# A change to a kernel

A Trainium2 kernel in Tile. Each change is traced through the code before it is run; then its result is given, and at the end why.

## The inputs

From the reference program:

~~~python
kernel_name = 'mk_xattn_ffn_d2_seqx_r4_1a9d7b'
~~~

The reference program's inputs, by name, type and shape:

~~~text
x: float32 [4, 512, 512]
ctx_1024: float32 [4, 512, 256]
L0_xattn_in_proj_w: float32 [512, 256]
L0_xattn_conv_w: float32 [512, 4]
L0_xattn_conv_b: float32 [512]
L0_xattn_x_proj_w: float32 [48, 512]
L0_xattn_dt_proj_w: float32 [512, 16]
L0_xattn_dt_proj_b: float32 [512]
L0_xattn_A_log: float32 [512, 16]
L0_xattn_D: float32 [512]
L0_ffn_gate_weight: float32 [64, 512]
L0_ffn_gate_up_proj: float32 [64, 384, 512]
L0_ffn_down_proj: float32 [64, 512, 192]
L0_ffn_similarity: float32 [64, 64]
L1_xattn_Wq: float32 [512, 2048]
L1_xattn_Wk: float32 [256, 2048]
L1_xattn_Wv: float32 [256, 2048]
L1_xattn_Wo: float32 [2048, 512]
L1_xattn_gq: float32 [128]
L1_xattn_gk: float32 [128]
L1_ffn_w1: float32 [2048, 512]
L1_ffn_w2: float32 [512, 2048]
~~~

## The kernel

This version passes the check below. Parts that the changes do not touch are left out, as marked.

~~~python
from contextlib import ExitStack
import concourse.bass as bass
import concourse.tile as tile
from concourse import mybir
from concourse._compat import with_exitstack
from concourse.masks import make_identity
F32 = mybir.dt.float32
F16 = mybir.dt.float16
BF16 = mybir.dt.bfloat16
I16 = mybir.dt.int16
I32 = mybir.dt.int32
U32 = mybir.dt.uint32
# ... lines 13 to 17 left out
P = 128
B, S, DM = 4, 512, 512
NT = B * S // P
NC = DM // P
CTX = 256
EPS = 1e-5
DS, DC, DR = 16, 4, 16
NG = 4
E, TOPK, SEL, FI = 64, 8, 4, 192
THRESH = 0.5
FL = FI - P
ROOMS = ((352, 2), (328, 4), (312, 8), (300, 12), (292, 16), (284, 24), (276, 30), (268, 36),
         (264, 40), (256, 46), (248, 54), (240, 58), (232, E))
THREE = 40
LESS = [(m - less, end) for (m, end), less in zip(ROOMS, [m for m, _ in ROOMS[1:]] + [0])]
ROOM = [next(m for m, end in ROOMS if i < end) for i in range(E)]
BASE = [2 * i + min(i, THREE) for i in range(E + 1)]
ROWS = [sum(ROOM[:i]) for i in range(E + 1)]
NB = BASE[E]
# ... lines 37 to 43 stand in the diff
class Common:
    def __init__(self, tc, pool):
        nc = tc.nc
        self.tc, self.nc, self.pool = tc, nc, pool
        self.ident = pool.tile([P, P], F32, name="ident")
        make_identity(nc, self.ident)
        self.ones = pool.tile([P, P], F32, name="ones")
        nc.vector.memset(self.ones, 1.0)
        self.half = pool.tile([P, 1], F32, name="mhalf")
        nc.vector.memset(self.half, -0.5)
    def gains(self, w):
        nc, pool = self.nc, self.pool
        g = pool.tile([HD, 2], F32, name="gains")
        nc.gpsimd.dma_start(g[:, 0:1], w["gq"])
        nc.gpsimd.dma_start(g[:, 1:2], w["gk"])
        self.gkq = pool.tile([HD, 1], F32, name="gkq")
        nc.gpsimd.tensor_tensor(self.gkq, g[:, 0:1], g[:, 1:2], ALU.mult)
        nc.gpsimd.tensor_scalar(self.gkq, self.gkq, HD ** -0.5, None, ALU.mult)
def rsqrt(nc, pool, out, v, tag):
    shape = list(out.shape)
    r = pool.tile(shape, F32, name=f"rs_r_{tag}", tag=f"rs_r_{tag}")
    t = pool.tile(shape, F32, name=f"rs_t_{tag}", tag=f"rs_t_{tag}")
    nc.scalar.activation(t, v, AF.Sqrt)
    nc.vector.reciprocal(r, t)
    nc.vector.tensor_tensor(t, r, r, ALU.mult)
    nc.vector.tensor_tensor(t, t, v, ALU.mult)
    nc.vector.tensor_scalar(t, t, -0.5, 1.5, ALU.mult, ALU.add)
    nc.vector.tensor_tensor(out, r, t, ALU.mult)
def layernorm_stats(nc, pool, xs, tag):
    n = len(xs)
    mv = pool.tile([P, n, 2], F32, name=f"mv_{tag}", tag=f"mv_{tag}")
    for i, x in enumerate(xs):
# ... lines 76 to 81 left out
    rsqrt(nc, pool, rstd, ve, tag)
    return mv, rstd
class Plan:
    def __init__(self):
        self.steps, self.count, self.now = [], 0, 0
    def at(self, time, f, *a):
        self.steps.append((time, self.count, f, a))
# ... lines 89 to 95 left out
class Stats:
    def __init__(self, cm, x_all, pool, work):
        self.cm, self.x_all, self.work = cm, x_all, work
        self.all = [pool.tile([P, 2, 4], F32, name=f"s_all{i}") for i in range(NT // 2)]
        self.rstd, self.nmr = ([t[:, :, k] for t in self.all] for k in (2, 3))
    def pair(self, i):
        nc = self.cm.nc
        mv, rstd, nmr = self.all[i], self.rstd[i], self.nmr[i]
        for t in range(2):
            st = self.work.tile([P, 6], F32, name="s_st")
            nc.vector.bn_stats(st, self.x_all[:, 2 * i + t, :])
# ... lines 107 to 112 left out
class Gate:
    W = E + SEL
    def __init__(self, cm, x_all, w, dr, const, work, rows, turned, psum, stats):
        self.cm, self.x_all, self.dr, self.stats = cm, x_all, dr, stats
# ... lines 117 to 120 left out
        self.four = const.tile([P, TOPK], F32, name="four")
        nc.vector.memset(self.four, 2.0)
        self.s = {}
    def norm(self, t):
        nc = self.nc
        n, i = divmod(t, 2)
        xn = self.s[t] = self.rows.tile([P, DM], F32, name="g_xn")
        nc.scalar.activation(xn, self.x_all[:, t, :], AF.Identity,
                             bias=self.stats.nmr[n][:, i:i + 1],
                             scale=self.stats.rstd[n][:, i:i + 1])
        nc.sync.dma_start(self.dr["xn"][t * P:(t + 1) * P, :], xn)
    def turn(self, t):
# ... lines 133 to 175 left out
def ssm_phase(ctx, cm, x_all, w, kv, router_stats):
    tc, nc = cm.tc, cm.nc
    pool = {n: ctx.enter_context(tc.tile_pool(name=f"a_p{n}", bufs=n)) for n in (1, 2, 3, 4, 5, 6)}
    cp = ctx.enter_context(tc.tile_pool(name="a_const", bufs=1))
    small = ctx.enter_context(tc.tile_pool(name="a_small", bufs=2))
    dp = ctx.enter_context(tc.tile_pool(name="a_dram", bufs=1, space=DRAM))
    ps = ctx.enter_context(tc.tile_pool(name="a_ps", bufs=1, space=PSUM))
    py = ctx.enter_context(tc.tile_pool(name="a_py", bufs=1, space=PSUM))
    pda = ctx.enter_context(tc.tile_pool(name="a_pda", bufs=2, space=PSUM))
    KC = CTX // P
    NP = DS // 2
# ... lines 187 to 217 left out
    for at, rows_ in ((slice(0, DR), slice(0, DR)), (slice(R // 2, R), slice(DR, DR + 2 * DS))):
# ... lines 219 to 252 left out
            nc.tensor.matmul(pin, winT[:, k, c * P:(c + 1) * P], s["ctx"][:, k, DC - 1:],
                             start=k == 0, stop=k == KC - 1)
    def take_conv_0(c):
# ... lines 256 to 261 left out
        nc.scalar.activation(u, pin, AF.Identity, bias=vecs["conv_b"][:, c:c + 1],
                             scale=vecs["conv_w"][:, c, DC - 1:])
# ... lines 264 to 274 left out
    def fold(c):
        t = wsc[c] = pool[3].tile([P, DC, CTX], F32, name="wsc", tag="dBu" if c < 3 else "hc")
        for j in range(DC):
            scale = vecs["conv_w"][:, c, j:j + 1]
# ... lines 279 to 315 left out
    def silu_gz(b):
        s = st[b]
        for c in range(NC):
            gz = pool[5].tile([P, S], F32, name="gz")
            nc.scalar.activation(gz, x_all[:, b * NC + c, :], AF.Silu, bias=s["nmr"][:, c:c + 1],
                                 scale=s["rstd"][:, c:c + 1])
# ... lines 322 to 332 left out
        for name, row in (("bb", g * NG), ("cb", DS + g * NG)):
# ... lines 334 to 373 left out
    def load_wv(n):
        g = n // (S // P) % (H // HG)
        cols = slice(g * HG * HD, (g + 1) * HG * HD)
# ... lines 377 to 381 left out
        at = slice(DC - 1 + kc * P, DC - 1 + (kc + 1) * P)
        for k in range(KC):
            nc.tensor.matmul(pv, st[b]["ctx"][:, k, at], Wv[:, k, :], start=k == 0,
                             stop=k == KC - 1)
# ... lines 386 to 399 left out
    def decays(q, early=False):
        if q < len(seq) and q not in dAs:
# ... lines 402 to 404 left out
            for j in range(2):
                n = 2 * i + j
                nc.scalar.activation(dAs[q][:, j, :], st[b]["delta"][c], AF.Exp,
                                     scale=negA[:, c, n:n + 1])
# ... lines 409 to 435 left out
    def direct(b, c):
        st[b]["Du"] = pool[1].tile([P, S], F32, name="Du")
        nc.scalar.activation(st[b]["Du"], st[b]["u"][c], AF.Copy, scale=vecs["D"][:, c:c + 1])
# ... lines 439 to 449 left out
        t = pool[1].tile([P, NC, P], F32, name="yg")
# ... lines 451 to 497 left out
    keys = Keys(cm, w, kv, cm.k_small, lambda n: pool[1].tile([P, S], F32, name=f"k_{n}",
                                                              tag={"sq": "e", "kT": "wt"}[n]),
                key_bank, lambda b: (st[b]["ctx"], DC - 1))
# ... lines 501 to 577 left out
    for q, (b, c, i) in enumerate(seq):
# ... lines 579 to 584 left out
        if i == 3:
            direct(b, c)
# ... lines 587 to 594 left out
        late = 6 if c == NC - 1 or q < NP else 1
        if i == late + 1:
# ... lines 597 to 599 left out
        if i == late:
# ... lines 601 to 629 left out
def moe_phase(ctx, cm, x_all, w, kv, dr, router_stats, out):
    tc, nc = cm.tc, cm.nc
    keep = ctx.enter_context(tc.tile_pool(name="b_keep", bufs=1))
    dp = ctx.enter_context(tc.tile_pool(name="b_dram", bufs=1, space=DRAM))
    y_dram = dp.tile([ROWS[E], DM], F32, name="y_dram")
    z_dram = dp.tile([NOV * P, DM], F32, name="z_dram")
    r = dict(wk=keep.tile([P, NT, TOPK], F32, name="wk"),
             pos=keep.tile([P, NT, TOPK], I32, name="pos"),
# ... lines 638 to 642 left out
    tern = Ternary(cm, keep, w)
    late = ctx.enter_context(tc.tile_pool(name="b_late", bufs=1))
    with ExitStack() as es:
        more = es.enter_context(tc.tile_pool(name="b_more", bufs=1))
        keys = Keys(cm, w, kv, cm.k_small, None, None, None)
        with tc.manual_schedule(), tc.tile_pool(name="e_w", bufs=4) as wp:
            ex = Experts(cm, w, dr, y_dram, r, wp)
            route(cm, x_all, w, dr, router_stats, r, more, late, keys, ex)
            ctx_k = ex.run(tern, more, late, keys, kv)
        many = nc.values_load(r["many"][0:1, 0:1], min_val=0, max_val=NOV)
# ... lines 653 to 659 stand in the diff
    for t in range(NT):
        for k in range(TOPK):
            combine_slot(cm, gp, x_all, y_dram, wk, pos, t, k)
def combine_slot(cm, pool, x_all, y_dram, wk, pos, t, k):
    nc = cm.nc
    yg = gather(nc, pool, "yg", DM, y_dram[:, :], pos[:, t, k:k + 1])
    nc.vector.scalar_tensor_tensor(x_all[:, t, :], yg, wk[:, t, k:k + 1], x_all[:, t, :],
                                   ALU.mult, ALU.add)
@with_exitstack
def route(ctx, cm, x_all, w, dr, router_stats, r, more, late, keys, ex):
    tc, nc = cm.tc, cm.nc
    cp = ctx.enter_context(tc.tile_pool(name="r_const", bufs=1))
    p2 = ctx.enter_context(tc.tile_pool(name="r_p2", bufs=2))
    p3 = ctx.enter_context(tc.tile_pool(name="r_p3", bufs=3))
    ps = ctx.enter_context(tc.tile_pool(name="r_ps", bufs=1, space=PSUM))
    pt2 = ctx.enter_context(tc.tile_pool(name="r_pt", bufs=2, space=PSUM))
# ... lines 676 to 678 left out
    LOW, SL = 11, TOPK
# ... lines 680 to 683 left out
    def iota(shape, name, pattern, mult=0, dtype=I32, long=False):
        t = late.tile(shape, dtype, name=name, tag="hq") if long else cp.tile(shape, dtype, name=name)
        gp.iota(t, pattern=pattern, base=0, channel_multiplier=mult)
        return t
    def cast(t, name, dtype=F32):
        f = c[name] = cp.tile(list(t.shape), dtype, name=name)
# ... lines 690 to 700 left out
    def made(name, shape, pattern, mult=0, dtype=F32):
# ... lines 702 to 715 left out
    router = Gate(cm, x_all, w, dr, cp, p2, p3, pt2, pl1, router_stats)
    nc.sync.dma_start(sim, w["similarity"])
    k_ctx = cp.tile([P, CTX // P, S], F32, name="k_ctx")
    heads = list(range(H // 2, H))
    banks = dict(pk="k", kpss="k")
    def load_keys():
        nc.sync.dma_start(k_ctx, w["ctxT"][:, S:2 * S].rearrange("(k p) s -> p k s", p=P))
        keys.load(H // 2, H, late, "hid")
    keys.row = lambda n: cp.tile([P, S], F32, name=f"k_{n}")
    keys.psum = lambda shape, name: pl1.tile(shape, F32, name=name, tag=banks[name])
    keys.ctx = lambda b: (k_ctx, 0)
    def some_key(pk="k", kpss="g_plT"):
        banks.update(pk=pk, kpss=kpss)
        keys.task(1, heads.pop(0))
    m48 = r["m48"] = more.tile([P, NT, 2, E], F16, name="m48")
    mT = late.tile([E, NT, P], F16, name="mT", tag="Th")
# ... lines 732 to 734 left out
    def count(t):
# ... lines 736 to 739 left out
        h, i = divmod(t, HALF)
# ... lines 741 to 807 left out
        at = slice(h * HALF, (h + 1) * HALF)
# ... lines 809 to 815 left out
        at = slice(h * HALF, (h + 1) * HALF)
        v = p2.tile([P, HALF, TOPK], I32, name="v")
        vec.tensor_scalar(v, top[:, at, :], -1.0, None, ALU.add)
        for out, op, by in ((col, ALU.arith_shift_right, 7), (lin, ALU.bitwise_and, P - 1)):
# ... lines 820 to 833 left out
        act.activation(ot, ol, AF.Copy, scale=c["tok"][:, t:t + 1])
        c["ot", t], c["ob", t] = ot, ob
    def tokens(t):
        if t == 0:
            c["list"] = pt2.tile([P, 3 * E], F32, name="plist", tag="pt")
# ... lines 839 to 853 left out
        ks = cp.tile([E, E], F32, name="keys")
# ... lines 855 to 858 left out
        c["at"] = cp.tile([E, E], F16, name="at")
        vec.tensor_scalar(c["at"], c["e"][0:E, :], place, None, ALU.is_equal)
# ... lines 861 to 866 left out
    def to_places():
# ... lines 868 to 874 left out
        pk = ps.tile([P, 3, E], F32, name="ptok", tag="big1")
# ... lines 876 to 884 left out
    made("bias", [1, HALF, E], [[0, HALF], [1 << LOW, E]], 0, BF16)
# ... lines 886 to 897 left out
    for t in range(2):
        ahead("norm", t)
        ahead("turn", t)
# ... lines 901 to 903 left out
    for t in range(0, NT, 2):
        ahead("turn", t + 2)
# ... lines 906 to 910 left out
        ahead("turn", t + 3)
# ... lines 912 to 961 left out
    plan.run()
    assert not heads
class Keys:
    KC = CTX // P
    KB = S // P
    def __init__(self, cm, w, kv, small, row, psum, ctx, direct=None):
        self.cm, self.nc, self.w, self.kv = cm, cm.nc, w, kv
        self.small, self.row, self.psum, self.ctx, self.direct = small, row, psum, ctx, direct
# ... lines 970 to 976 stand in the diff
                                   self.w["Wk"][:, cols].rearrange("(k p) e -> p k e", p=P))
        for h in range(h0, h1):
            self.wk[h] = t[:, :, (h - h0) * HD:(h - h0 + 1) * HD]
    def task(self, b, h):
        ctx, at = self.ctx(b)
        pk = self.psum([HD, S], "pk")
        for k in range(self.KC):
            self.nc.tensor.matmul(pk, self.wk[h][:, k, :], ctx[:, k, at:at + S], start=k == 0,
                                  stop=k == self.KC - 1)
        self.pk = b, h, pk
    def evict(self):
# ... lines 988 to 997 stand in the diff
            return
        i, sq = self.sq
        pss = self.psum([P, self.KB], "kpss")
        for j in range(self.KB):
            self.nc.tensor.matmul(pss[:, j:j + 1], sq[:, j * P:(j + 1) * P], self.cm.ones[:, 0:1],
                                  start=True, stop=True)
        self.sq, self.pss = None, (i, pss)
    def take(self):
        if self.pss is None:
            return
        i, pss = self.pss
# ... lines 1009 to 1015 stand in the diff
        self.pss = None
def gather(nc, pool, name, width, table, index):
    n = index.shape[0]
    t = pool.tile([P, width], F32, name=name)
    nc.gpsimd.indirect_dma_start(out=t[0:n, :], out_offset=None, in_=table,
                                 in_offset=bass.IndirectOffsetOnAxis(ap=index, axis=0))
    return t
class Expert:
    def __init__(self, cm, wp, sp, yp, ps, pg, po, w, xn_dram):
        self.cm, self.nc = cm, cm.nc
        self.wp, self.sp, self.yp, self.ps, self.pg, self.po = wp, sp, yp, ps, pg, po
        self.w, self.xn_dram = w, xn_dram
    def load(self, widx, toks):
        s = {}
        self.load_rows(s, toks)
        self.load_weights(s, widx)
        return s
    def load_rows(self, s, toks):
        s["n"] = [t.shape[0] for t in toks]
        s["xg"] = [gather(self.nc, self.wp, f"xg{min(j, 1)}", DM, self.xn_dram[:, :], t)
                   for j, t in enumerate(toks)]
# ... lines 1037 to 1042 left out
    def turn_x(self, s, j):
# ... lines 1044 to 1075 left out
    def down(self, s, outs):
        nc, n, h, wd, W = self.nc, s["n"], s["h"], s["wd"], DM // 2
        rows = [slice(j * P, j * P + m) for j, m in enumerate(n)]
        halves = slice(0, FL), slice(FL, P)
        narrow = len(n) == 3 and n[2] <= P // 2
        wide = n[:2] if narrow else n
        pos = [self.po.tile([P, DM], F32, name="po") for _ in n]
        for j, m in enumerate(wide):
            nc.tensor.matmul(pos[j][0:m, :], h[:, 0, rows[j]], wd[:, 0, :], start=True, stop=False)
        if narrow:
            parts = [(pos[2][i * FL:i * FL + n[2], 0:W], slice(i * W, (i + 1) * W))
                     for i in range(2)]
            for out, at in parts:
                nc.tensor.matmul(out, h[:, 0, rows[2]], wd[:, 0, at], start=True, stop=False)
            for (out, at), half in zip(parts, halves):
                nc.tensor.matmul(out, h[half, 1, rows[2]], wd[half, 1, at], start=False, stop=True)
        for j, m in enumerate(wide):
            half = halves[j % 2]
            nc.tensor.matmul(pos[j][0:m, :], h[half, 1, rows[j]], wd[half, 1, :], start=False,
                             stop=True)
        for j, (m, out) in enumerate(zip(n, outs)):
            yo = self.yp.tile([P, DM], F32, name="yo")
            if narrow and j == 2:
                for (po, at), half, copy in zip(parts, halves,
# ... lines 1100 to 1103 left out
            else:
                (nc.scalar.copy if j == 1 else nc.vector.tensor_copy)(yo[0:m, :], pos[j][0:m, :])
                nc.sync.dma_start(out, yo[0:m, :])
class Experts:
    def __init__(self, cm, w, dr, y_dram, r, wp):
        self.cm, self.w, self.dr, self.y_dram, self.r, self.wp = cm, w, dr, y_dram, r, wp
# ... lines 1110 to 1119 left out
    def run(self, tern, more, late, keys, kv):
        with ExitStack() as es:
            return self.run_in(es, tern, more, late, keys, kv)
    def run_in(self, ctx, tern, more, late, keys, kv):
        cm, ex, st = self.cm, self.ex, self.st
        tc = cm.tc
        ex.sp = ctx.enter_context(tc.tile_pool(name="e_s", bufs=2))
        ex.yp = ctx.enter_context(tc.tile_pool(name="e_y", bufs=3))
        ex.ps = ctx.enter_context(tc.tile_pool(name="e_ps", bufs=2, space=PSUM))
        ex.pg = ctx.enter_context(tc.tile_pool(name="e_pg", bufs=3, space=PSUM))
        ex.po = ctx.enter_context(tc.tile_pool(name="e_po", bufs=3, space=PSUM))
        tp = ctx.enter_context(tc.tile_pool(name="e_t", bufs=2))
        kp = ctx.enter_context(tc.tile_pool(name="e_k", bufs=1))
        key_list, ctx_k = key_tasks(keys, self.w, kp, late, ex.ps)
        slots, norms = slot_tasks(cm, self.dr, kv, self.r, more, ex.ps)
        tasks = slots + tern.tasks(tp, ex.ps) + norms
# ... lines 1136 to 1140 left out
        for i in range(E + 2):
# ... lines 1142 to 1144 left out
            for m in range(3):
                if 1 <= i <= E:
                    ex.gate_up(st[i - 1], m)
                if i < E:
                    ex.turn_x(st[i], m)
            if i >= 2 and key_list:
                key_list.pop(0)()
            if i >= 2:
                ends = list(range(ROWS[i - 2], ROWS[i - 1], P)) + [ROWS[i - 1]]
                ex.down(st[i - 2], [self.y_dram[r0:r1, :] for r0, r1 in zip(ends, ends[1:])])
                while tasks and done < (i - 1) * many / QUOTA:
                    tasks.pop(0)()
                    done += 1
            keys.squares()
        assert not tasks and not key_list
# ... lines 1160 to 1188 stand in the diff
    vec, gp, act, pe = nc.vector, nc.gpsimd, nc.scalar, nc.tensor
    c = {}
    codes, chosen = r["codes"], r["chosen"]
    wt = r["weights"] = pool.tile([P, NT, E], F32, name="wt")
    tmp = pool.tile([P, NT, E], F32, name="slot_tmp")
    LOW = 11
    top = pool.tile([P, NT, TOPK], F32, name="slot_top")
    def rooms():
        place, room, nov = r["place"], r["room"], r["nov"]
        t = pool.tile([E, 1], F32, name="s_t")
        for n, (less, end) in enumerate(LESS):
            out = room if n == 0 else t
            vec.tensor_scalar(out, place, float(end), float(less), ALU.is_lt, ALU.mult)
# ... lines 1202 to 1207 left out
        first = c["first"] = pool.tile([E, 1], F32, name="s_first")
        for n, (less, end) in enumerate(LESS):
            out = first if n == 0 else t
            vec.tensor_scalar(out, place, float(end), float(less), ALU.min, ALU.mult)
            if n > 0:
                vec.tensor_tensor(first, first, t, ALU.add)
# ... lines 1214 to 1219 left out
        vec.tensor_tensor(first, first, e, ALU.subtract)
# ... lines 1221 to 1224 left out
    def row(name):
        d = pool.tile([E, E], F32, name="s_diag")
        vec.tensor_scalar(d, cm.ident[0:E, 0:E], c[name], None, ALU.mult)
        pp = ps.tile([P, E], F32, name="prow", tag="pt")
        pe.matmul(pp, cm.ones[0:E, :], d, start=True, stop=True)
        c[name] = pool.tile([P, E], F32, name=f"s_{name}_row")
        vec.tensor_copy(c[name], pp)
    def load():
        nc.sync.dma_start(wt, dr["z"][:, :, 0, 0:E].rearrange("t p e -> p t e"))
# ... lines 1234 to 1242 left out
    def remap(q):
        at = slice(q * NC, (q + 1) * NC)
# ... lines 1245 to 1253 left out
    def inside(n):
# ... lines 1255 to 1258 left out
        elif n == 2:
            vec.tensor_tensor(codes, codes, bmid(c["first"], NT), ALU.add)
# ... lines 1261 to 1265 left out
    def weight(k, n):
# ... lines 1267 to 1271 left out
        else:
            vec.tensor_reduce(r["wk"][:, :, k:k + 1], tmp, AX.X, ALU.add)
# ... lines 1274 to 1276 left out
        vec.tensor_tensor(r["wk"], r["wk"], f, ALU.mult)
        vec.tensor_scalar(f, top, -1.0, 0.0, ALU.add, ALU.max)
        vec.tensor_copy(r["pos"], f)
    KB = S // P
    late = {b * H + h for b, h in KEYS_LATE}
    cols = []
# ... lines 1283 to 1288 left out
    def key_norms(step):
        if step == 0:
            c["rk"] = pool.tile([P, n], F32, name="krk")
# ... lines 1292 to 1317 left out
def rest(ctx, cm, x_all, w, xn_dram, z_dram, r, many):
    tc, nc = cm.tc, cm.nc
    vec, gp = nc.vector, nc.gpsimd
    cp = ctx.enter_context(tc.tile_pool(name="o_const", bufs=1))
    p2 = ctx.enter_context(tc.tile_pool(name="o_p2", bufs=2))
    shape = [P, NT, TOPK]
    def iota(shape, name, pattern, mult=0, dtype=F32):
# ... lines 1325 to 1337 left out
    with tc.tile_pool(name="o_ps", bufs=1, space=PSUM) as ps:
# ... lines 1339 to 1366 left out
        ef, inner, over, wo, row = (cp.tile(shape, F32, name=f"o_{n}")
# ... lines 1368 to 1389 left out
        pos = cp.tile(shape, I32, name="o_pos")
# ... lines 1391 to 1393 left out
        parts = []
        for name, op, by in (("blk", ALU.arith_shift_right, 7), ("lin", ALU.bitwise_and, P - 1)):
# ... lines 1396 to 1401 left out
        for t in range(NT):
            for k in range(TOPK):
                ob = p2.tile([P, NOV], F16, name="o_ob")
                vec.tensor_scalar(ob, iota_b16, parts[0][:, t, k:k + 1], None, ALU.is_equal)
                ol = p2.tile([P, P], F16, name="o_ol")
                vec.tensor_scalar(ol, iota_p16, parts[1][:, t, k:k + 1], tokf[:, t:t + 1],
                                  ALU.is_equal, ALU.mult)
                nc.tensor.matmul(ptok, ol, ob, start=t == 0 and k == 0,
                                 stop=t == NT - 1 and k == TOPK - 1)
# ... lines 1411 to 1424 left out
    ps = ctx.enter_context(tc.tile_pool(name="o_eps", bufs=1, space=PSUM))
    pg = ctx.enter_context(tc.tile_pool(name="o_pg", bufs=3, space=PSUM))
    ex = Expert(cm, wp, wp, wp, ps, pg, ps, w, xn_dram)
    with tc.For_i(0, many, 1) as i:
        at = wp.tile([P, 2], I32, name="o_at")
        vec.tensor_copy(at[:, 0:1], tok[:, bass.ds(i, 1)])
        vec.tensor_copy(at[:, 1:2], widx[:, bass.ds(i, 1)])
        s = ex.load(at[:, 1:2], [at[:, 0:1]])
        ex.turn_x(s, 0)
# ... lines 1434 to 1436 left out
    combine(cm, x_all, z_dram, wo, pos)
class Ternary:
    def __init__(self, cm, keep, w):
        self.cm, self.w = cm, w
# ... lines 1441 to 1445 left out
    def tasks(self, pool, ps):
        cm, nc = self.cm, self.cm.nc
        L = NC * DH // (2 * NC)
        def load(n, c):
            t = pool.tile([P, L], F32, name="wf")
            if n == 0:
                nc.sync.dma_start(t, self.w["w1T"][c // 2 * P:(c // 2 + 1) * P,
                                                   c % 2 * L:(c % 2 + 1) * L])
            else:
                k = L // DM
                src = self.w["w2T"].rearrange("(k p) o -> p k o", p=P)
                nc.sync.dma_start(t.rearrange("p (k o) -> p k o", k=k),
                                  src[:, c * k:(c + 1) * k, :])
            return t
        loads = [(n, c) for n in range(2) for _ in range(2) for c in range(2 * NC)]
        ready = []
        def fetch():
            if loads:
                ready.append(load(*loads.pop(0)))
        def add(n, c):
            nc.vector.tensor_reduce(self.part[n][:, c:c + 1], ready.pop(0), AX.X, ALU.add,
                                    apply_absolute_value=True)
            fetch()
# ... lines 1469 to 1475 left out
        def round_(n, c):
# ... lines 1477 to 1479 left out
            nc.scalar.activation(self.out[n][:, c * L:(c + 1) * L], t, AF.Copy, bias=-MAGIC)
            fetch()
        nc.vector.tensor_copy(self.identb, cm.ident)
        calls = [(fetch,), (fetch,)]
        for n in range(2):
            calls += [(add, n, c) for c in range(2 * NC)] + [(mean, n)]
            calls += [(round_, n, c) for c in range(2 * NC)]
        return [lambda f=f, a=a: f(*a) for f, *a in calls]
def quantize(nc, out, t, scale):
# ... lines 1489 to 1495 stand in the diff
    pmm = ctx.enter_context(tc.tile_pool(name="c_pmm", bufs=3, space=PSUM))
    psc = ctx.enter_context(tc.tile_pool(name="c_psc", bufs=2, space=PSUM))
    ptr = ctx.enter_context(tc.tile_pool(name="c_ptr", bufs=2, space=PSUM))
    pav = ctx.enter_context(tc.tile_pool(name="c_pav", bufs=1, space=PSUM))
    W4 = HG * HD
    KB = S // P
    NG4 = H // HG
    half = pool[1].tile([P, HG], F32, name="half")
    nc.vector.memset(half, -0.5)
    groups = [(b, g) for b in range(B) for g in range(NG4)]
    heads = [(b, g, h) for b, g in groups for h in range(HG)]
    xnTs, st = {}, {}
    ks, vs, eTs, oTs, es = {}, {}, {}, {}, {}
    rows = [(t, k) for t in range(NT) for k in range(TOPK)]
    ygs = []
    def fetch(n, into=None):
        for _ in range(n):
            t, k = rows.pop(0)
            yg = pool[4].tile([P, DM], F32, name="yg") if into is None else into
            nc.gpsimd.indirect_dma_start(
                out=yg, out_offset=None, in_=y_dram[:, :],
                in_offset=bass.IndirectOffsetOnAxis(ap=pos[:, t, k:k + 1], axis=0))
            ygs.append((yg, t, k))
    def add(n):
        for _ in range(n):
            yg, t, k = ygs.pop(0)
            nc.vector.scalar_tensor_tensor(x_all[:, t, :], yg, wk[:, t, k:k + 1], x_all[:, t, :],
                                           ALU.mult, ALU.add)
    def stats(t, name):
        sts = small.tile([P, 6], F32, name=f"st_{name}")
        nc.vector.bn_stats(sts, x_all[:, t, :])
        mv = small.tile([P, 2], F32, name=f"mv_{name}")
        nc.vector.bn_aggr(mv, sts)
        ve = small.tile([P, 1], F32, name=f"ve_{name}")
        nc.gpsimd.tensor_scalar(ve, mv[:, 1:2], EPS, None, ALU.add)
        rstd = small.tile([P, 1], F32, name=f"rstd_{name}")
        nc.gpsimd.tensor_tensor(rstd, ve, half[:, 0:1], ALU.pow)
        st[name, t] = mv, rstd
    def normed(t, name):
        mv, rstd = st.pop((name, t))
        xn = st[name, t] = pool[1].tile([P, DM], F32, name=f"xn_{name}")
        nc.vector.tensor_scalar(xn, x_all[:, t, :], mv[:, 0:1], rstd, ALU.subtract, ALU.mult)
        return xn
    def turn_x(t):
# ... lines 1540 to 1545 left out
    def load_q(j):
# ... lines 1547 to 1552 left out
    def load_o(b, g):
        s = st[b, g]
        s["Wo"] = pool[2].tile([P, HG, DM], F32, name="Wo")
        nc.sync.dma_start(s["Wo"], w["Wo"][g * W4:(g + 1) * W4, :].rearrange("(h p) e -> p h e",
                                                                             p=P))
    def load_kv(n):
        if n < len(heads):
            b, g, h = heads[n]
            kT = pool[3].tile([HD, S], F32, name="kT")
            nc.sync.dma_start(kT, kv["k"][b, g * HG + h])
            rk = pool[2].tile([HD, S], F32, name="rk")
            first = (b * H + g * HG + h) * KB
            r = kv["r"][first:first + KB, :].rearrange("n p -> (n p)")
            nc.sync.dma_start(rk, r.unsqueeze(0).to_broadcast([HD, S]))
# ... lines 1567 to 1576 stand in the diff
        pq = pmm.tile([P, HG, HD], F32, name="pq", tag="pmm")
        for c in range(NC):
            nc.tensor.matmul(pq.rearrange("p h d -> p (h d)"), xnTs[b * NC + i][:, c, :],
                             s["Wq"][:, c, :], start=c == 0, stop=c == NC - 1)
        sq = pool[1].tile([P, HG, HD], F32, name="sq")
        nc.scalar.activation(sq, pq, AF.Square)
        s["q"] = pq, sq
    def norm_q(b, g):
        pq, sq = st[b, g]["q"]
        ms = small.tile([P, HG], F32, name="qms")
        nc.vector.tensor_reduce(ms, sq, AX.X, ALU.add)
        rq = small.tile([P, HG], F32, name="rq")
        nc.gpsimd.tensor_scalar(ms, ms, 1.0 / HD, EPS, ALU.mult, ALU.add)
        nc.gpsimd.tensor_tensor(rq, ms, half, ALU.pow)
        st[b, g]["q"] = pq, rq
    def scale_q(b, g):
        pq, rq = st[b, g]["q"]
        qn = st[b, g]["q"] = pool[1].tile([P, HG, HD], F32, name="qn")
        nc.vector.tensor_tensor(qn, pq, rq.unsqueeze(2).to_broadcast([P, HG, HD]), ALU.mult)
    def turn_q(b, g, i):
        s = st[b, g]
        if i == 0:
            s["qT"] = pool[2].tile([HD, HG, S], F32, name="qT")
        qn = s.pop("q")
        pt = ptr.tile([P, HG, P], F32, name="pqt", tag="pt")
        for h in range(HG):
            nc.tensor.transpose(pt[:, h, :], qn[:, h, :], cm.ident)
        nc.scalar.copy(s["qT"][:, :, i * P:(i + 1) * P], pt)
    def scores(n, i):
        b, g, h = heads[n]
        pscore = psc.tile([P, S], F32, name="psc")
        nc.tensor.matmul(pscore, st[b, g]["qT"][:, h, i * P:(i + 1) * P], ks[n],
                         start=True, stop=True)
        mx = small.tile([P, 1], F32, name="mx")
        nc.vector.tensor_reduce(mx, pscore, AX.X, ALU.max, negate=True)
        e = pool[3].tile([P, S], F32, name="e")
        tot = small.tile([P, 1], F32, name="tot")
        nc.scalar.activation(e, pscore, AF.Exp, bias=mx, accum_out=tot)
        es[n, i] = e, tot
    def weights(n, i):
# ... lines 1617 to 1619 left out
    def turn(n, i):
        if i == 0:
            eTs[n] = pool[1].tile([P, KB, S], F32, name="eT")
        e, _ = es.pop((n, i))
        pt = ptr.tile([P, KB, P], F32, name="pet", tag="pt")
        for kc in range(KB):
            nc.tensor.transpose(pt[:, kc, :], e[:, kc * P:(kc + 1) * P], cm.ident)
        nc.scalar.copy(eTs[n][:, :, i * P:(i + 1) * P], pt)
    def values(n):
        po = pav.tile([HD, S], F32, name="po")
        eT, v = eTs.pop(n), vs.pop(n)
        for kc in range(KB):
            nc.tensor.matmul(po, v[:, kc, :], eT[:, kc, :], start=kc == 0, stop=kc == KB - 1)
        oTs[n] = pool[7].tile([HD, S], F32, name="oT")
        nc.scalar.copy(oTs[n], po)
    def project(j, i, pool=pmm, tag="pmm"):
        b, g = groups[j]
        px = pool.tile([P, DM], F32, name="px", tag=tag)
        for h in range(HG):
            nc.tensor.matmul(px, oTs[j * HG + h][:, i * P:(i + 1) * P], st[b, g]["Wo"][:, h, :],
                             start=h == 0, stop=h == HG - 1)
        st["px", i] = px
    def take_projected(j, i):
        xv = x_all[:, groups[j][0] * NC + i, :]
# ... lines 1644 to 1646 left out
    w1 = tern.out[0].rearrange("p (c o) -> p c o", c=NC)
    w2 = tern.out[1].rearrange("p (k o) -> p k o", k=NH)
    ff = {}
    def scales(mx, wm, name):
        nc.vector.tensor_scalar(mx, mx, EPS, None, ALU.max)
        sc = small.tile([P, 1], F32, name=f"sc{name}")
        nc.vector.reciprocal(sc, mx)
        nc.vector.tensor_scalar(sc, sc, 127.0, None, ALU.mult)
        de = small.tile([P, 1], F32, name=f"de{name}")
        nc.vector.tensor_scalar(de, mx, 1.0 / 127.0, wm, ALU.mult, ALU.mult)
        return sc, de
    def turn_b(qT, q, n, name):
        pt = ptr.tile([P, n, P], BF16, name=f"pt{name}", tag="pt")
        for c in range(n):
            nc.tensor.transpose(pt[:, c, :], q[:, c * P:(c + 1) * P], tern.identb)
# ... lines 1662 to 1667 left out
    def ffn_xq(t):
        sc, de = ff.pop(t)
        xq = pool[1].tile([P, DM], BF16, name="xq")
        quantize(nc, xq, st.pop(("d", t)), sc)
        ff[t] = de, xq
    def ffn_xT(t):
        de, xq = ff.pop(t)
        xT = pool[1].tile([P, NC, P], BF16, name="Tx")
        turn_b(xT, xq, NC, "x")
        ff[t] = de, xT
    def ffn_up(t, half):
        if half == 0:
            de, xT = ff.pop(t)
            turn = t >= NT - NC and t % 2
            hid = (pool[1] if turn else late).tile([P, DH], F32, name="hid",
# ... lines 1683 to 1686 left out
        hid = ff[t][0]
# ... lines 1688 to 1693 left out
    def ffn_max(t, n):
        hid, hmx = ff[t]
        nc.vector.tensor_reduce(hmx[:, n:n + 1], hid[:, n * CH:(n + 1) * CH], AX.X, ALU.max,
                                apply_absolute_value=True)
    def ffn_h(t):
        hid, hmx = ff.pop(t)
        mx = small.tile([P, 1], F32, name="mxb")
        nc.vector.tensor_reduce(mx, hmx, AX.X, ALU.max)
        turn = t >= NT - NC and t % 2
        hq = (pool[2] if turn else late).tile([P, DH], BF16, name="hq", tag="qT" if turn else "hq")
        ff[t] = hid, hq, *scales(mx, tern.mean[1], "b")
    def ffn_hq(t, n):
        hid, hq, sc, de = ff[t]
        at = slice(n * CH, (n + 1) * CH)
        quantize(nc, hq[:, at], hid[:, at], sc)
    def ffn_hT(t, n):
        hid, hq, sc, de = ff[t]
        if n == 0:
            ff["hT"] = late.tile([P, NH, P], BF16, name="Th")
        turn_b(ff["hT"][:, n * 8:(n + 1) * 8, :], hq[:, n * 8 * P:(n + 1) * 8 * P], 8, "h")
# ... lines 1714 to 1719 left out
    def ffn_y(t):
        *_, de = ff.pop(t)
        po = ff.pop(("po", t))
        y = ff[t] = pool[1].tile([P, DM], F32, name="y", tag="sq" if t >= NT - NC else "xn_d")
        nc.vector.scalar_tensor_tensor(y, po, de, x_all[:, t, :], ALU.mult, ALU.add)
    def store(t):
        nc.sync.dma_start(out[t * P:(t + 1) * P, :], ff.pop(t))
    front, back = {}, {}
    def put(where, u, f, *a):
        where.setdefault(u, []).append((f, *a))
    last = len(groups) - 1
    for n, (b, g, h) in enumerate(heads):
        j = n // HG
        u = n * KB
        if j < last and j > 0:
            after = groups[j + 1]
            put(front, u + 1, queries, *after, h)
            put(back, u + 2, norm_q, *after)
            put(back, u + 3, scale_q, *after)
            put(front, u + 4, turn_q, *after, h)
        if j > 0:
            put(front, u + 4, project, j - 1, h)
            put(back, u + 5, take_projected, j - 1, h)
        if h == 0:
            put(back, u, load_q, j + 2)
            put(back, u + 1, load_o, b, g)
        put(back, u + 3, load_kv, n + 3)
        put(back, u + 3, norm_k, n + 2)
        at = n % H
        if b + 1 < B:
            for k in range(3):
                if 0 <= 3 * (at - 2) + k < NC * TOPK:
                    put(back, u + k, add, 1)
            if 0 <= 3 * (at - 1) < NC * TOPK:
                put(back, u + 2, fetch, min(3, NC * TOPK - 3 * (at - 1)))
            if at >= 11 and at < 15:
                t = (b + 1) * NC + at - 11
                put(back, u + 1, stats, t, "c")
                put(back, u + 3, normed, t, "c")
                put(front, u + 4, turn_x, t)
        if b > 0 and h == 1:
            t = (b - 1) * NC + g
            put(back, u + 2, stats, t, "d")
            put(back, u + 4, ffn_x, t)
            put(back, u + 5, ffn_xq, t)
            put(front, u + 6, ffn_xT, t)
            put(front, u + 7, ffn_up, t, 0)
            put(front, u + 11, ffn_up, t, 1)
            for k, at in enumerate((8, 9, 12, 12)):
                put(back, u + at, ffn_max, t, k)
            put(back, u + 12, ffn_h, t)
            for k in range(4):
                put(back, u + 13 + k // 2, ffn_hq, t, k)
            put(front, u + 14, ffn_hT, t, 0)
            put(front, u + 15, ffn_hT, t, 1)
            put(front, u + 15, ffn_down, t, 0)
            put(front, u + 19, ffn_down, t, 1)
            put(back, u + 20, ffn_y, t)
            put(back, u + 21, store, t)
    def do(where, u):
        for f, *a in where.pop(u, []):
# ... lines 1781 to 1836 stand in the diff
        nc.scalar.copy(rows, pr)
        for b in (2, 3):
            at = (b * H + first) * KB
# ... lines 1840 to 1846 stand in the diff
        f(*a)
    load_q(2)
# ... lines 1849 to 1861 stand in the diff
            scores(n, i)
        if i == 2:
            values(n - 1)
        turn(*divmod(u - 2, KB))
        do(front, u)
        if n < len(heads):
            weights(*divmod(u - 1, KB))
        do(back, u)
        if u == len(heads) * KB:
            weights(*divmod(u - 1, KB))
    values(len(heads) - 1)
    for u in range(u + 1, u + 10):
        do(front, u)
        do(back, u)
    assert not front
    t0 = (B - 1) * NC
    def first(i):
# ... lines 1879 to 1882 left out
    for i in range(2):
        first(i)
# ... lines 1885 to 1887 left out
    for i in range(NC + 1):
# ... lines 1889 to 1913 left out
        if i + 2 < NC:
            first(i + 2)
@with_exitstack
def whole(ctx, tc, io):
    nc = tc.nc
    keep = ctx.enter_context(tc.tile_pool(name="keep", bufs=1))
    x_all = keep.tile([P, NT, DM], F32, name="x_all")
    cm = Common(tc, keep)
    dp = ctx.enter_context(tc.tile_pool(name="kv", bufs=1, space=DRAM))
    kv = dict(v=dp.tile([B, H // HG, P, S // P, HG * HD], F32, name="v_dram"),
              k=dp.tile([B, H, HD, S], F32, name="k_dram"),
              ms=dp.tile([P, B * H * (S // P)], F32, name="ms_dram"),
              r=dp.tile([B * H * (S // P), P], F32, name="r_dram"))
    dr = dict(xn=dp.tile([B * S, DM], F32, name="xn_dram"),
              z=dp.tile([NT, P, 3, Gate.W], F32, name="z_dram"))
    cm.k_small = ctx.enter_context(tc.tile_pool(name="k_small", bufs=2))
    stats = Stats(cm, x_all, keep, cm.k_small)
    with tc.manual_schedule():
        ssm_phase(cm, x_all, io, kv, stats)
    moe_phase(cm, x_all, io, kv, dr, stats, io["out"])
def kernel(**inputs):
# ... lines 1935 to 1942 left out
    cols = np.r_[0:FI, FI + P:2 * FI, FI:FI + P]
# ... lines 1944 to 1980 left out
~~~

## The check

Each version is built for the chip and then run in the instruction-level simulator with its race detector on. The run must end, and the outputs must be finite and agree with the reference within bounds. A version can fail by a data race, a semaphore race, a deadlock, NaN or inf, wrong values, a read of memory that it has not written, or a refusal by the build. The simulator fills memory that was never written with NaN and refuses most reads of bytes that still belong to an earlier tile. Tile gives a tile its slot at its first write; tiles of one tag take their slots in the order in which the code first writes them, while other ready work may be reordered; a deadlock over slots is found when the kernel is built.

## Change 1, to the kernel above

~~~diff
--- before.py
+++ after.py
@@ -37,7 +37,7 @@
 NOV = (B * S * TOPK - (ROOM[-1] - P + 1)) // P
 H, HD = 16, 128
 HG = 4
-KEYS_LATE = [(b, h) for b in (2, 3) for h in range(8, H)]
+KEYS_LATE = [(b, h) for b in (2, 3) for h in range(6, H)]
 DH = 2048
 RESET = 1e30
 MAGIC = 12582912.0
@@ -653,7 +653,7 @@
         with tc.If(many > 0):
             rest(cm, x_all, w, dr["xn"], z_dram, r, many)
     with tc.manual_schedule():
-        attend(cm, x_all, w, kv, y_dram, r["wk"], r["pos"], tern, late, ctx_k, keys.wk, out)
+        attend(cm, x_all, w, kv, y_dram, r["wk"], r["pos"], tern, late, ctx_k, keys, out)
 @with_exitstack
 def combine(ctx, cm, x_all, y_dram, wk, pos):
     gp = ctx.enter_context(cm.tc.tile_pool(name="b_comb", bufs=8))
@@ -970,7 +970,7 @@
         self.wk = {}
         self.pk = self.sq = self.pss = None
     def load(self, h0, h1, pool, tag):
-        t = pool.tile([P, self.KC, (h1 - h0) * HD], F32, name="k_w", tag=tag)
+        t = self.w_tile = pool.tile([P, self.KC, (h1 - h0) * HD], F32, name="k_w", tag=tag)
         for h in range(h0, h1, HG):
             cols = slice(h * HD, min(h + HG, h1) * HD)
             self.nc.sync.dma_start(t[:, :, cols.start - h0 * HD:cols.stop - h0 * HD],
@@ -988,10 +988,14 @@
         if self.pk is None:
             return
         b, h, pk = self.pk
-        sq, kT = self.row("sq"), self.row("kT")
+        sq, parts = self.row("sq"), self.row("kT")
+        if not isinstance(parts, list):
+            parts = [parts]
         self.nc.scalar.activation(sq, pk, AF.Square)
-        self.nc.scalar.activation(kT, pk, AF.Copy, scale=self.cm.gkq)
-        self.nc.sync.dma_start(self.kv["k"][b, h], kT)
+        for n, kT in enumerate(parts):
+            cols = slice(n * S // len(parts), (n + 1) * S // len(parts))
+            self.nc.scalar.activation(kT, pk[:, cols], AF.Copy, scale=self.cm.gkq)
+            self.nc.sync.dma_start(self.kv["k"][b, h, :, cols], kT)
         self.pk, self.sq = None, (b * H + h, sq)
     def squares(self):
         if self.sq is None:
@@ -1009,7 +1013,7 @@
         if self.direct is None:
             ms = self.small.tile([P, self.KB], F32, name="k_ms")
         else:
-            ms, self.direct = self.direct[:, 0:self.KB], self.direct[:, self.KB:]
+            ms = self.direct(*divmod(i, H))
         self.nc.scalar.activation(ms, pss, AF.Copy, bias=EPS, scale=1.0 / HD)
         if self.direct is None:
             self.nc.sync.dma_start(self.kv["ms"][:, i * self.KB:(i + 1) * self.KB], ms)
@@ -1160,29 +1164,23 @@
         return ctx_k
 def key_tasks(keys, w, pool, late, ps):
     nc = keys.nc
-    left = [(b, h) for b in (2, 3) for h in (6, 7)] + [(1, h) for h in range(3, H // 2)]
-    late_b = KEYS_LATE[0][0]
+    left = [(1, h) for h in range(3, H // 2)]
     ctx = {}
     keys.row = lambda n: pool.tile([P, S], F32, name=f"k_{n}")
     keys.psum = lambda shape, name: ps.tile(shape, F32, name=name, tag="pt")
     keys.ctx = lambda b: (ctx[b], 0)
-    def load(b0, h0, b, h):
-        if b != b0:
-            t = ctx[b] = late.tile([P, CTX // P, S], F32, name="k_ctx",
-                                   tag="hq" if b > late_b else "Th")
-            nc.sync.dma_start(t, w["ctxT"][:, b * S:(b + 1) * S].rearrange("(k p) s -> p k s",
-                                                                           p=P))
-        if h // (2 * HG) != h0 // (2 * HG):
-            h0 = h // (2 * HG) * 2 * HG
-            keys.load(h0, h0 + 2 * HG, late, "hid")
+    def load(b, tag):
+        ctx[b] = late.tile([P, CTX // P, S], F32, name="k_ctx", tag=tag)
+        nc.sync.dma_start(ctx[b], w["ctxT"][:, b * S:(b + 1) * S].rearrange("(k p) s -> p k s", p=P))
     def task(n):
         keys.task(*left[n])
         keys.evict()
-        if n + 1 < len(left):
-            load(*left[n], *left[n + 1])
-        else:
-            load(*left[n], late_b, KEYS_LATE[0][1])
-    load(-1, -1, *left[0])
+        if n + 1 == len(left):
+            load(2, "Th")
+            keys.load(H // 2, H, late, "hid")
+    load(1, "Th")
+    keys.load(0, H // 2, late, "hid")
+    load(3, "hq")
     return [lambda n=n: task(n) for n in range(len(left))], ctx
 def slot_tasks(cm, dr, kv, r, pool, ps):
     nc = cm.nc
@@ -1489,7 +1487,7 @@
     nc.vector.tensor_scalar(t, t, scale, MAGIC, ALU.mult, ALU.add)
     nc.gpsimd.tensor_scalar(out, t, -MAGIC, 1.0, ALU.add, ALU.mult)
 @with_exitstack
-def attend(ctx, cm, x_all, w, kv, y_dram, wk, pos, tern, late, ctx_k, wk_k, out):
+def attend(ctx, cm, x_all, w, kv, y_dram, wk, pos, tern, late, ctx_k, made, out):
     tc, nc = cm.tc, cm.nc
     pool = {n: ctx.enter_context(tc.tile_pool(name=f"c_p{n}", bufs=n)) for n in (1, 2, 3, 4, 7)}
     small = ctx.enter_context(tc.tile_pool(name="c_small", bufs=3))
@@ -1567,10 +1565,10 @@
             vs[n] = pool[4].tile([P, KB, HD], F32, name="v")
             nc.sync.dma_start(vs[n], kv["v"][b, g, :, :, h * HD:(h + 1) * HD])
             ks[n] = kT, rk
-    def norm_k(n):
+    def norm_k(n, engine=nc.gpsimd):
         if n < len(heads):
             kT, rk = ks[n]
-            nc.gpsimd.tensor_tensor(kT, kT, rk, ALU.mult)
+            engine.tensor_tensor(kT, kT, rk, ALU.mult)
             ks[n] = kT
     def queries(b, g, i):
         s = st[b, g]
@@ -1781,56 +1779,67 @@
             f(*a)
     n_ms = len(KEYS_LATE) * KB
     ms = pool[1].tile([P, n_ms], F32, name="k_ms")
+    first = KEYS_LATE[0][1]
     inside = [False]
+    def column(b, h):
+        n = ((b - 2) * (H - first) + h - first) * KB
+        return ms[:, n:n + KB]
     def key_row(n):
         if not inside[0]:
             return pool[7].tile([P, S], F32, name=f"k_{n}", tag="oT")
-        return (late.tile([P, S], F32, name="k_kT", tag="Th") if n == "kT" else
-                pool[1].tile([P, S], F32, name="k_sq", tag="xn_d"))
+        return ([pool[1].tile([P, S // 2], F32, name=f"k_kT{tag}", tag=tag) for tag in ("xq", "Tx")]
+                if n == "kT" else pool[1].tile([P, S], F32, name="k_sq", tag="xn_d"))
     def key_bank(shape, name):
         if name == "kpss":
             return pav.tile(shape, F32, name=name, tag="po")
         return (pmm.tile(shape, F32, name=name, tag="pmm") if inside[0] else
                 psc.tile(shape, F32, name=name, tag="psc"))
     keys = Keys(cm, w, kv, small, key_row, key_bank,
-                lambda b: (ctx_k[b], 0), direct=ms)
-    keys.wk = wk_k
-    first = KEYS_LATE[0][1]
+                lambda b: (ctx_k[b], 0), direct=column)
+    keys.wk = made.wk
+    order = [(b, h) for h in list(range(8, H)) + [6, 7] for b in (2, 3)]
+    def load_last():
+        t = made.w_tile[:, :, 0:2 * HD]
+        nc.sync.dma_start(t, w["Wk"][:, first * HD:(first + 2) * HD].rearrange("(k p) e -> p k e",
+                                                                               p=P))
+        for n in range(2):
+            keys.wk[first + n] = t[:, :, n * HD:(n + 1) * HD]
     load_q(0)
-    load_kv(0)
     steps = []
     def later(time, f, *a):
         steps.append((time, len(steps), f, a))
-    GAP, FLIGHT = 1.25, 3.5
+    GAP, FLIGHT, TILE = 1.25, 5, 12
     wide = pool[1].tile([P, KB, S], F32, name="yg_first", tag="eT")
-    for n in range(NC * TOPK):
-        later(n * GAP, fetch, 1, wide[:, n - KB] if KB <= n < 2 * KB else None)
-        later(n * GAP + FLIGHT, add, 1)
     for i in range(NC):
-        end = (i + 1) * TOPK * GAP + FLIGHT
+        for k in range(TOPK):
+            later(i * TILE + k * GAP, fetch, 1, wide[:, k - KB] if k >= KB and i < 2 else None)
+            later(i * TILE + k * GAP + FLIGHT, add, 1)
+        end = i * TILE + TOPK * GAP + FLIGHT - 0.5
         later(end, stats, i, "c")
-        later(end + 2.5, normed, i, "c")
-        later(end + 3, turn_x, i)
-        for g, t in ((0, end + 4), (1, end + 9)):
+        later(end + 2, normed, i, "c")
+        later(end + 2.6, turn_x, i)
+        for g, t in ((0, end + 3.5), (1, end + 8.5)):
             later(t, queries, 0, g, i)
-            later(t + 5.5, norm_q, 0, g)
-            later(t + 8, scale_q, 0, g)
-            later(t + 8.5, turn_q, 0, g, i)
-        later(end + 14, scores, 0, i)
+            later(t + 5, norm_q, 0, g)
+            later(t + 7.3, scale_q, 0, g)
+            later(t + 7.8, turn_q, 0, g, i)
+        later(end + 13, scores, 0, i)
         if i < KB - 1:
-            later(end + 18, weights, 0, i)
+            later(end + 17, weights, 0, i)
         if i < KB - 2:
-            later(end + 19, turn, 0, i)
-    for f, n, time in ((load_q, 1, 6), (load_kv, 1, 12), (load_kv, 2, 18),
-                       (norm_k, 0, 20.5), (norm_k, 1, 30.5), (norm_k, 2, 40.5)):
+            later(end + 18, turn, 0, i)
+    for f, n, time in ((load_kv, 0, 8.1), (load_q, 1, 13.3), (load_kv, 1, 17), (load_kv, 2, 25)):
         later(time, f, n)
+    later(24, load_last)
+    for n in range(3):
+        later(20.5 + 12 * n, norm_k, n, nc.vector)
     def some_keys(b, h):
         keys.task(b, h)
         keys.squares()
         keys.evict()
         keys.take()
     def last_keys():
-        rsqrt(nc, small, ms, ms, "late")
+        rsqrt(nc, pool[1], ms, ms, "late")
         pr = ptr.tile([n_ms, P], F32, name="pkr", tag="pt")
         nc.tensor.transpose(pr, ms, cm.ident)
         rows = pool[1].tile([n_ms, P], F32, name="k_rows", tag="xn_d")
@@ -1840,7 +1849,7 @@
             nc.sync.dma_start(kv["r"][at:at + n_ms // 2, :],
                               rows[(b - 2) * n_ms // 2:(b - 1) * n_ms // 2, :])
     for i in range(H // 2):
-        later(2.6 * i if i < 7 else 22, some_keys, *KEYS_LATE[i])
+        later(2.6 * i if i < 7 else 22, some_keys, *order[i])
     later(26, keys.squares)
     later(26.5, keys.take)
     for *_, f, a in sorted(steps, key=lambda x: x[:2]):
@@ -1849,13 +1858,14 @@
     load_o(0, 0)
     load_kv(3)
     inside[0] = True
-    for i in range(H // 2):
+    rest = order[H // 2:]
+    for i, (b, h) in enumerate(rest):
         u = KB * (i + 1) + 3
-        put(front, u, keys.task, *KEYS_LATE[H // 2 + i])
+        put(front, u, keys.task, b, h)
         put(back, u, keys.evict)
         put(front, u + 1, keys.squares)
         put(back, u + 1, keys.take)
-    put(back, KB * (H // 2 + 1) + 4, last_keys)
+    put(back, KB * (len(rest) + 1) + 4, last_keys)
     for u in range(KB, len(heads) * KB + 2):
         n, i = divmod(u, KB)
         if n < len(heads):
~~~

### Trace

1. Hunks in order.
- `KEYS_LATE` grows to heads 6..15 of batches 2, 3: 20 keys, `n_ms` = 80.
- `attend` receives `keys` as `made`; `Keys.load` records `w_tile` (tag "hid").
- `evict` accepts a list of kT parts; `take` calls `direct(b, h)`.
- `key_tasks`: only (1,3)..(1,7) remain; ctx 1 and 2 on "Th", ctx 3 on "hq", weights on "hid".
- `norm_k` takes an engine.
- `column`, `key_row` (tags "xq", "Tx"), `order`, `load_last` (rewrites part of `w_tile`), new step times, `wide` used by two token tiles.
- `rsqrt` temporaries move to `pool[1]`; 12 keys run inside the main loop; `last_keys` moves.

2. Are the loads in `key_tasks` complete? The order is `load(1, "Th")`, `keys.load(0, 8)`, `load(3, "hq")`, five tasks on ctx[1], then `load(2, "Th")` and `keys.load(8, 16)`. ctx[2] takes the one "Th" slot after the readers of ctx[1], all written earlier. At the end `w_tile` holds heads 8..15, shape [128, 2, 1024]. `wk[6]`, `wk[7]` still name the older tile until `load_last` rebinds them. "hq" earlier held the long iota of `route`, which ends before `run_in`. Its last use is in left-out lines.

3. Indices of `ms`. `column(2,6)` gives n = 0; `column(2,15)` gives 36; `column(3,6)` gives 40; `column(3,15)` gives 76, ending at 80. `last_keys` stores `rows[0:40]` at (32+6)·4 = 152, up to 192, and `rows[40:80]` at 216, up to 256, the last row of `r_dram`. `pr` is [80, 128] fp32, 512 bytes per partition. `order` holds all 20 pairs, so every column has a `take`.

4. Does `load_last` overwrite weights still needed? It writes columns 0:256, heads 8 and 9. `order[0:8]` is (2,8), (3,8), (2,9), (3,9), (2,10), (3,10), (2,11), (3,11), at times 0, 2.6, 5.2, 7.8, 10.4, 13, 15.6, 22. Heads 8 and 9 end at 7.8; `later(24, load_last)` follows, on the same tile, so Tile orders it after those matmuls. Heads 6 and 7 are `rest[8:12]`, all later.

5. Prologue tags, with `end` = 12i + 14.5, so 14.5, 26.5, 38.5, 50.5.
- `wide` slices: tile 0 fetches k = 4..7 at 5..8.75 and adds at 10..13.75; tile 1 rewrites them at 17..20.75. Each rewrite follows its add. The last add, 25.75, precedes `turn(0,0)` at 32.5, which takes "eT".
- "yg", 4 slots: tile 2 fetches k = 4 at 24+5 = 29, and the add of k = 0 is also at 29, listed earlier, so it sorts first. The same tie holds for k = 5..7, in exact multiples of 0.25.
- "pmm", 3 banks: pq(0,i) lives from 18+12i to 25.3+12i, pq(1,i) from 23+12i to 30.3+12i. At 30 two are live.
- `st[b,g]["q"]`: g = 0 is popped at 25.8, rewritten at 30; g = 1 popped at 30.8, rewritten at 35.
- "psc", 2 banks: key banks end at 22, scores start at 27.5.
- `load_kv(2)` at 25 takes the "rk" slot freed by `norm_k(0)` at 20.5. `norm_k` 1 and 2 at 32.5 and 44.5 follow their loads, and `scores(0,0)` follows `norm_k(0)`. Three fp32 SBUF operands from partition 0 are legal on VectorE.
- `load_q(1)` at 13.3 precedes `queries(0,1,0)` at 23.

6. When do the inside keys run? u = 4(i+1)+3 gives 7, 11, ..., 35 for i = 0..7 (heads 12..15), then 39 (2,6), 43 (3,6), 47 (2,7), 51 (3,7). The last `take` is at back 52; `last_keys` is at 4·13+4 = 56. The first reader of batch 2 keys is `load_kv(32)`, at u = 4·29+3 = 119.

7. Do the borrowed tags meet the FFN? The first FFN group is n = 17 (b = 1, h = 1), u = 68: `ffn_x` at 72 ("xn_d"), `ffn_xq` at 73 ("xq"), `ffn_xT` at 74 ("Tx"), `ffn_up` at 75 ("hid"), `ffn_h` at 80 ("hq"), `ffn_hT` at 82 ("Th"). The last key use of `w_tile` and of both ctx tiles is at 51, of "xq" and "Tx" at back 51, and `k_rows` takes "xn_d" at 56, after the last `squares` at 52. Each half kT is [128, 256] fp32, 1024 bytes, equal to `xq` [128, 512] bf16 and `Tx` [128, 4, 128] bf16. ctx[2] now stays in "Th" to 51, and kT has left that tag, so no slot cycle forms there.

8. `evict` inside. ScalarE reads `pk[:, 0:256]` and `pk[:, 256:512]`, each stored to matching columns of `kv["k"][b, h]`. Both engines that touch the bank, TensorE then ScalarE, go through one tile. Each half slot is freed by its own DMA.

9. PSUM slots inside, more trips than before. At front 4m+3 the key bank joins pq (front 4m+1 to back 4m+3); px from front 4m was freed at back 4m+1. That is at most three. For n < 4 no queries run; trips 7..35 and 39..51 have one shape. `kpss` takes the single "po" bank at front 4m, freed at back 4m; `values` takes it at 4m+2 and frees it by its copy.

10. `rsqrt(nc, pool[1], ms, ms, "late")`. `r` and `t` are distinct tags, 320 bytes each. `ms` is last read by `t * v`, then written by the final multiply. In `pool[1]` this costs 640 bytes against 3·2·256 = 1536 freed in `small`; `k_ms` grows by 64. "hq" holds 4096 bytes of ctx, as `hq` itself does.

11. Who made keys (2,6), (2,7), (3,6), (3,7) visible to `key_norms`? It builds `late` from `KEYS_LATE`, and the column list is in left-out lines, so the `ms_dram` reads cannot be traced. Rows 152..159 and 216..223 of `r_dram` are written by `last_keys`. The drain of the last pending `take` in the expert phase also lies in left-out lines; with five tasks, trips 2..6, it falls early.

12. Weighing. No printed line yields a fault. The riskiest new access is the rewrite of `made.w_tile[:, :, 0:2 * HD]`, closed by `later(24, load_last)` standing after the last head-9 task at 7.8 and before heads 6 and 7 at u = 39. The residual risks are a slot cycle in the retimed prologue and the unseen column list of `key_norms`. The forecast is a pass.

Verdict before the run: it passes the check (chance of passing: 77 in 100).

### Result

The version passed the check.

## Why change 1 passed

A near version deadlocked:

~~~text
DeadlockException: Deadlock detected!
Tile k_kT_13091 (needed by I-13093, InstActivation from kernel.py::993) is waiting for a slot of tag 'Th' of pool 'b_late' (bufs=1); all of that tag's slots are held by k_ctx_6104.
Tile psc_13133 (needed by I-13134, InstMatmult from kernel.py::1602) is waiting for a slot of tag 'psc' (without tag= or offset=, a tile's tag is its name) of pool 'c_psc' (bufs=2); all of that tag's slots are held by psc_13095, psc_13117.
[cut]
~~~

From that version to this one:

~~~diff
--- before.py
+++ after.py
@@ -989,8 +989,12 @@
             return
         b, h, pk = self.pk
-        sq, kT = self.row("sq"), self.row("kT")
+        sq, parts = self.row("sq"), self.row("kT")
+        if not isinstance(parts, list):
+            parts = [parts]
         self.nc.scalar.activation(sq, pk, AF.Square)
-        self.nc.scalar.activation(kT, pk, AF.Copy, scale=self.cm.gkq)
-        self.nc.sync.dma_start(self.kv["k"][b, h], kT)
+        for n, kT in enumerate(parts):
+            cols = slice(n * S // len(parts), (n + 1) * S // len(parts))
+            self.nc.scalar.activation(kT, pk[:, cols], AF.Copy, scale=self.cm.gkq)
+            self.nc.sync.dma_start(self.kv["k"][b, h, :, cols], kT)
         self.pk, self.sq = None, (b * H + h, sq)
     def squares(self):
@@ -1784,6 +1788,6 @@
         if not inside[0]:
             return pool[7].tile([P, S], F32, name=f"k_{n}", tag="oT")
-        return (late.tile([P, S], F32, name="k_kT", tag="Th") if n == "kT" else
-                pool[1].tile([P, S], F32, name="k_sq", tag="xn_d"))
+        return ([pool[1].tile([P, S // 2], F32, name=f"k_kT{tag}", tag=tag) for tag in ("xq", "Tx")]
+                if n == "kT" else pool[1].tile([P, S], F32, name="k_sq", tag="xn_d"))
     def key_bank(shape, name):
         if name == "kpss":
~~~

The tightest place is the tag "Th" of `late`, which has one slot. The new `order` alternates batches 2 and 3, so ctx[2], loaded by `load(2, "Th")`, is still read inside the main loop, last by key (2,7) at u = 47. In the passing kernel `KEYS_LATE[0:8]` finished batch 2 in the prologue, which freed "Th" before `late.tile([P, S], F32, name="k_kT", tag="Th")` was first written.

The near version kept that line. Its message shows `k_kT_13091` waiting for "Th", whose only slot `k_ctx_6104` holds. That tile is ctx[2]: `load(3, "hq")` puts ctx[3] elsewhere, and ctx[1] gave up the slot before `load(2, "Th")` wrote ctx[2], which the prologue keys have already read. Its release needs matmuls that stand later in the schedule than the first inside `evict` at u = 7. The wait on "psc" is likely a consequence of the stalled ScalarE activation. The rule comes from the message: a tile waits for a slot until the holder is released. A deadlock found at build gives no program.

This version closes it in `key_row` with `for tag in ("xq", "Tx")`. The two [128, 256] fp32 halves, 1024 bytes each, use tags that the FFN first writes at u = 73 and 74, after the last `evict` at u = 51. Behaviour on the chip: not run.

The trace in hindsight. The forecast was right. Step 7 decided it: it saw ctx[2] staying in "Th" and kT leaving that tag, the cycle the near version hit. One number there is false: "ctx[2] now stays in "Th" to 51" and the last use "of both ctx tiles is at 51". ctx[2] is last read by (2,7) at 47; only ctx[3] and `w_tile` reach 51. Step 12 ranked `load_last` riskiest, not "Th". Steps 2 and 11 rested on left-out lines (earlier "hq" uses, the `key_norms` columns, the last `take`). The pass settles those for the simulator only; the prologue slots are settled by the build.

To carry over. When a change reorders tasks so that a tile in a one-slot tag is read later, find its new last reader and check that the next tile borrowing that tag is first written after it, or that this reader needs neither that write nor work that stands behind it.
